# Layer-norm application moved from the Scalar engine to the Vector engine, with per-half signalling to the transposes and a reordered Vector prologue

A Trainium2 kernel in raw Bass, reviewed for correctness before it was run.

## The reference

~~~python
import numpy as np
import jax
import jax.numpy as jnp
def _softmax(x, axis=-1):
    return jax.nn.softmax(x, axis=axis)
def _gelu(x):
    return jax.nn.gelu(x, approximate=True)
def _silu(x):
    return jax.nn.silu(x)
def _sigmoid(x):
    return jax.nn.sigmoid(x)
def _layernorm(x, axis=-1, eps=1e-05):
    m = jnp.mean(x, axis=axis, keepdims=True)
    v = jnp.var(x, axis=axis, keepdims=True)
    return (x - m) / jnp.sqrt(v + eps)
def _scatter_add(tgt, idx, src, axis=0):
    return tgt.at[idx].add(src)
def _segment_sum(src, seg, n):
    return jax.ops.segment_sum(src, seg, n)
kernel_name = 'mk_flamingo_gated_d1_seqx_r8_09de60'
def setup_inputs(seed: int=0):
    np.random.seed(seed)
    _w = jnp.asarray
    def _rec_inputs():
        import jax
        import jax.numpy as jnp
        _rk = jax.random.key(seed)
        x = -0.000125 + 0.9999 * jax.random.normal(jax.random.fold_in(_rk, 1), (8, 256, 256), jnp.float32)
        _lenS = 256 - jax.random.randint(jax.random.fold_in(_rk, 7), (8,), 0, max(1, 256 // 4) + 1, jnp.int32)
        _lenS2 = 64 - jax.random.randint(jax.random.fold_in(_rk, 8), (8,), 0, max(1, 64 // 4) + 1, jnp.int32)
        _ctx_2048P = jax.random.normal(jax.random.fold_in(_rk, 11), (8, 16, 256), jnp.float32)
        _ctx_2048c = jax.random.dirichlet(jax.random.fold_in(_rk, 511), 0.3 * jnp.ones((16,), jnp.float32), (8, 64))
        _ctx_2048t = jnp.einsum('bsk,bkd->bsd', _ctx_2048c, _ctx_2048P)
        _ctx_2048t = _ctx_2048t * jax.lax.rsqrt(jnp.mean(jnp.square(_ctx_2048t)) + 1e-12) * 0.953939
        ctx_2048 = 0.00222621 + 0.99962 * (_ctx_2048t + 0.3 * jax.random.normal(jax.random.fold_in(_rk, 611), (8, 64, 256), jnp.float32))
        itok_Sx4_0_63 = jax.random.randint(jax.random.fold_in(_rk, 12), (256, 4), 0, 64, jnp.int32)
        _g = jax.random.normal(jax.random.fold_in(_rk, 9001), (2, 1), jnp.float32)
        _g = jnp.sign(_g) * jnp.maximum(jnp.abs(_g), 1.0) + (_g == 0) * 1.0
        g_xattn = _g[0]
        g_ffn = _g[1]
        return (x, ctx_2048, itok_Sx4_0_63, g_xattn, g_ffn)
    x, ctx_2048, itok_Sx4_0_63, g_xattn, g_ffn = _rec_inputs()
    def _L0_xattn_setup():
        import math
        import jax, jax.numpy as jnp
        import numpy as np
        B, S, D, N, K, TOPK = (4, 512, 256, 64, 4, 2)
        key = jax.random.key(seed)
        k0, k1, k2, k3, k4 = jax.random.split(key, 5)
        token_states = jax.random.normal(k0, (B, S, D), dtype=jnp.float32)
        set_states = jax.random.normal(k1, (B, N, D), dtype=jnp.float32)
        desc_router = jax.random.normal(k2, (N, D), dtype=jnp.float32)
        token_to_sets = jax.random.randint(k3, (S, K), 0, N)
        bound = 1.0 / math.sqrt(D)
        W_q = jax.random.uniform(k4, (D, D), jnp.float32, -bound, bound)
        b_q = jnp.zeros((D,), jnp.float32)
        return {'token_states': token_states, 'set_states': set_states, 'desc_router': desc_router, 'W_q': W_q, 'b_q': b_q, 'token_to_sets': token_to_sets}
    _L0_xattn_all = _L0_xattn_setup()
    _L0_xattn_in = {k: v for k, v in _L0_xattn_all.items() if k in ('desc_router', 'W_q', 'b_q')}
    del _L0_xattn_all
    def _L0_ffn_setup():
        import jax, jax.numpy as jnp
        import numpy as np
        BLOCK_SIZE = 32
        HIDDEN_SIZE = 256
        MLP_DIM = 2048
        NVFP4_LUT = jnp.array([0.0, 0.5, 1.0, 1.5, 2.0, 3.0, 4.0, 6.0, 0.0, -0.5, -1.0, -1.5, -2.0, -3.0, -4.0, -6.0], dtype=jnp.float32)
        def dequant_nvfp4(W_packed, scales, block=BLOCK_SIZE):
            N = W_packed.shape[0]
            low = W_packed & 15
            high = W_packed >> 4 & 15
            idx = jnp.stack([low, high], axis=-1).reshape(N, -1)
            vals = NVFP4_LUT[idx]
            K = vals.shape[1]
            vals = vals.reshape(N, K // block, block) * scales[:, :, None]
            return vals.reshape(N, K)
        key = jax.random.key(seed)
        ks = jax.random.split(key, 7)
        x = jax.random.normal(ks[0], (4, 32, HIDDEN_SIZE), dtype=jnp.float32)
        gate_W_packed = jax.random.randint(ks[1], (MLP_DIM, HIDDEN_SIZE // 2), 0, 32, dtype=jnp.int32)
        gate_scales = jax.random.uniform(ks[2], (MLP_DIM, HIDDEN_SIZE // BLOCK_SIZE), dtype=jnp.float32) * 0.1 + 0.001
        up_W_packed = jax.random.randint(ks[3], (MLP_DIM, HIDDEN_SIZE // 2), 0, 32, dtype=jnp.int32)
        up_scales = jax.random.uniform(ks[4], (MLP_DIM, HIDDEN_SIZE // BLOCK_SIZE), dtype=jnp.float32) * 0.1 + 0.001
        down_W_packed = jax.random.randint(ks[5], (HIDDEN_SIZE, MLP_DIM // 2), 0, 32, dtype=jnp.int32)
        down_scales = jax.random.uniform(ks[6], (HIDDEN_SIZE, MLP_DIM // BLOCK_SIZE), dtype=jnp.float32) * 0.1 + 0.001
        return {'x': x, 'gate_W_packed': gate_W_packed, 'gate_scales': gate_scales, 'up_W_packed': up_W_packed, 'up_scales': up_scales, 'down_W_packed': down_W_packed, 'down_scales': down_scales}
    _L0_ffn_all = _L0_ffn_setup()
    _L0_ffn_in = {k: v for k, v in _L0_ffn_all.items() if k in ('gate_W_packed', 'gate_scales', 'up_W_packed', 'up_scales', 'down_W_packed', 'down_scales')}
    del _L0_ffn_all
    return {'x': x, 'ctx_2048': ctx_2048, 'itok_Sx4_0_63': itok_Sx4_0_63, 'g_xattn': g_xattn, 'g_ffn': g_ffn, 'L0_xattn_desc_router': _L0_xattn_in['desc_router'], 'L0_xattn_W_q': _L0_xattn_in['W_q'], 'L0_xattn_b_q': _L0_xattn_in['b_q'], 'L0_ffn_gate_W_packed': _L0_ffn_in['gate_W_packed'], 'L0_ffn_gate_scales': _L0_ffn_in['gate_scales'], 'L0_ffn_up_W_packed': _L0_ffn_in['up_W_packed'], 'L0_ffn_up_scales': _L0_ffn_in['up_scales'], 'L0_ffn_down_W_packed': _L0_ffn_in['down_W_packed'], 'L0_ffn_down_scales': _L0_ffn_in['down_scales']}
def reference(x, ctx_2048, itok_Sx4_0_63, g_xattn, g_ffn, L0_xattn_desc_router, L0_xattn_W_q, L0_xattn_b_q, L0_ffn_gate_W_packed, L0_ffn_gate_scales, L0_ffn_up_W_packed, L0_ffn_up_scales, L0_ffn_down_W_packed, L0_ffn_down_scales):
    import jax
    import jax.numpy as jnp
    def _L0_xattn_ref(token_states, set_states, desc_router, W_q, b_q, token_to_sets):
        import math
        import jax, jax.numpy as jnp
        import numpy as np
        B, S, D, N, K, TOPK = (4, 512, 256, 64, 4, 2)
        batch, seq_len, d = token_states.shape
        num_sets = set_states.shape[1]
        scale = 1.0 / math.sqrt(d)
        q = jnp.einsum('bsd,ed->bse', token_states, W_q) + b_q
        scores = jnp.einsum('bse,ne->bsn', q, desc_router) * scale
        valid = token_to_sets >= 0
        mask = ((token_to_sets[:, :, None] == jnp.arange(num_sets)[None, None, :]) & valid[:, :, None]).any(axis=1)
        neg_inf = jnp.array(-jnp.inf, scores.dtype)
        scores = jnp.where(mask[None, :, :], scores, neg_inf)
        topk_vals, topk_idx = jax.lax.top_k(scores, TOPK)
        b_i = jnp.arange(batch)[:, None, None]
        s_i = jnp.arange(seq_len)[None, :, None]
        scores = jnp.full_like(scores, neg_inf).at[b_i, s_i, topk_idx].set(topk_vals)
        weights = jax.nn.softmax(scores, axis=-1)
        return jnp.einsum('bsn,bnd->bsd', weights, set_states)
    def _L0_ffn_ref(x, gate_W_packed, gate_scales, up_W_packed, up_scales, down_W_packed, down_scales):
        import jax, jax.numpy as jnp
        import numpy as np
        BLOCK_SIZE = 32
        HIDDEN_SIZE = 256
        MLP_DIM = 2048
        NVFP4_LUT = jnp.array([0.0, 0.5, 1.0, 1.5, 2.0, 3.0, 4.0, 6.0, 0.0, -0.5, -1.0, -1.5, -2.0, -3.0, -4.0, -6.0], dtype=jnp.float32)
        def dequant_nvfp4(W_packed, scales, block=BLOCK_SIZE):
            N = W_packed.shape[0]
            low = W_packed & 15
            high = W_packed >> 4 & 15
            idx = jnp.stack([low, high], axis=-1).reshape(N, -1)
            vals = NVFP4_LUT[idx]
            K = vals.shape[1]
            vals = vals.reshape(N, K // block, block) * scales[:, :, None]
            return vals.reshape(N, K)
        B, S, H = x.shape
        xt = x.reshape(B * S, H)
        Wg = dequant_nvfp4(gate_W_packed, gate_scales)
        Wu = dequant_nvfp4(up_W_packed, up_scales)
        Wd = dequant_nvfp4(down_W_packed, down_scales)
        gate = jnp.einsum('th,nh->tn', xt, Wg)
        up = jnp.einsum('th,nh->tn', xt, Wu)
        gelu = jnp.tanh(0.7978845608028654 * (gate + 0.044715 * gate ** 3)) * gate * 0.5 + gate * 0.5
        inter = gelu * up
        out = jnp.einsum('tn,hn->th', inter, Wd)
        return out.reshape(B, S, H)
    x = x + jnp.tanh(g_xattn[0]) * _L0_xattn_ref(_layernorm(x, axis=-1), ctx_2048, L0_xattn_desc_router, L0_xattn_W_q, L0_xattn_b_q, itok_Sx4_0_63)
    x = x + jnp.tanh(g_ffn[0]) * _L0_ffn_ref(_layernorm(x, axis=-1), L0_ffn_gate_W_packed, L0_ffn_gate_scales, L0_ffn_up_W_packed, L0_ffn_up_scales, L0_ffn_down_W_packed, L0_ffn_down_scales)
    return x
_drawn_inputs = setup_inputs
def setup_inputs(seed=0):
    import zlib
    import numpy as np
    out = dict(_drawn_inputs(seed))
    spreads = {'L0_xattn_b_q': (0.0, 0.1)}
    factors = {}
    for name, (base, spread) in spreads.items():
        noise = np.random.default_rng([zlib.crc32(name.encode()), seed]).standard_normal(out[name].shape)
        drawn = base * np.exp(spread * noise) if base else spread * noise
        out[name] = jnp.asarray(drawn.astype(out[name].dtype))
    for name, factor in factors.items():
        out[name] = (out[name] * factor).astype(out[name].dtype)
    return out
~~~

## The kernel before

This version passed the check below.

Parts that the change does not touch are left out, as marked.

~~~python
from contextlib import ExitStack
import concourse.bass as bass
from concourse import mybir
ALU = mybir.AluOpType
ACT = mybir.ActivationFunctionType
F32 = mybir.dt.float32
F32R = mybir.dt.float32r
F16 = mybir.dt.float16
I32 = mybir.dt.int32
U32 = mybir.dt.uint32
U8 = mybir.dt.uint8
F8E5 = mybir.dt.float8e5
P = 128
LN_EPS = 1e-5
MASKED = -3.0e38
GELU_CUBIC = 0.044715
GELU_SCALE = 0.7978845608028654
LOW_NIBBLES = 0x0F0F0F0F
CODE_BITS = 0x8E8E8E8E - (1 << 32)
FP4_SHIFT = 16384.0
def build_program(
    nc: bass.Bass,
# ... lines 23 to 37 left out
):
    BATCH, SEQ, D = x.shape
    SETS = ctx_sets.shape[1]
    PICKS = token_sets.shape[1]
    MLP = gate_packed.shape[0]
    KT = D // P
    TILES = BATCH * SEQ // P
    CT = 4
    CHUNKS = TILES // CT
    TOK = CT * P
    HALVES = SEQ // P
    CB = CT // HALVES
    ST = HALVES * P
    UNITS = MLP // P
    CODES = 3 * D // 2
    WU = 3 * D
    BLK = 32
    SU = WU // BLK
    PG = 2
    PRING = 4
    RING = 2
    SCORE_SCALE = float(D) ** -0.5
    assert KT == 2 and HALVES == 2 and UNITS % RING == 0 and down_packed.shape[0] == D
    LEAD = 2
    DECODE_LEAD = 3
    COMPACT_LEAD = 4
    LAG = 2
    (STATS_1, CENTER_1, TURN_1, SCORE, WEIGH, SPREAD, TURN_PROBS, ATTEND, STATS_2, CENTER_2,
     TURN_2) = range(11)
    SEQ_BEGIN = (0, 4)
    AT_OUT = (12, 15)
# ... lines 69 to 71 left out
    with ExitStack() as stack:
        def sb(name, shape, dt=F32):
            return stack.enter_context(nc.sbuf_tensor(name, shape, dt))
        def psum(name, shape):
            return stack.enter_context(nc.psum_tensor(name, shape, F32))
        def sem(name):
            return stack.enter_context(nc.semaphore(name))
        x_sb = sb("x_sb", [P, TILES, D])
        ctx_sb = sb("ctx_sb", [SETS, BATCH, D])
        tok_sb = sb("tok_sb", [P, HALVES, PICKS], I32)
        router_sb = sb("router_sb", [SETS, D])
        bq_sb = sb("bq_sb", [P, KT])
        router_t = sb("router_t", [P, KT, SETS])
        score_w = sb("score_w", [P, KT, SETS])
        iota_i = sb("iota_i", [P, SETS], I32)
        iota_f = sb("iota_f", [P, SETS])
        allowed = sb("allowed", [P, HALVES, SETS])
        score_bias = sb("score_bias", [P, HALVES, SETS])
        gates_in = sb("gates_in", [P, 2])
        gates = sb("gates", [P, 2])
        half_gate = sb("half_gate", [P, 2])
        ident = sb("ident", [P, P])
        minus_half = sb("minus_half", [P, HALVES])
        stats = sb("stats", [P, CB, HALVES, 6])
        mean_var = sb("mean_var", [P, CB, HALVES, 2])
        var_eps = sb("var_eps", [P, CB, HALVES])
        rstd = sb("rstd", [P, CB, HALVES])
        shift = sb("shift", [P, CB, HALVES])
        normed = sb("normed", [P, CB, HALVES, D])
        ln1_t = sb("ln1_t", [P, CB, KT, ST])
        scores = sb("scores", [P, CB, HALVES, SETS])
        top8 = sb("top8", [P, CB, HALVES, 8])
        top8_at = sb("top8_at", [P, CB, HALVES, 8], U32)
        top2_at = sb("top2_at", [P, CB, HALVES, 2])
        lead = sb("lead", [P, CB, HALVES])
        lead_tanh = sb("lead_tanh", [P, CB, HALVES])
        w_first = sb("w_first", [P, CB, HALVES])
        w_second = sb("w_second", [P, CB, HALVES])
        probs_a = sb("probs_a", [P, HALVES, SETS])
        probs_b = sb("probs_b", [P, HALVES, SETS])
        probs = sb("probs", [P, CB, HALVES, SETS])
        probs_t = sb("probs_t", [SETS, CB, ST])
        out_t = sb("out_t", [P, KT, TOK])
# ... lines 115 to 152 left out
        router_turned = sem("router_turned")
        router_copied = sem("router_copied")
        score_w_done = sem("score_w_done")
        score_w_copied = sem("score_w_copied")
        gates_ready = sem("gates_ready")
        compacted = sem("compacted")
        lined_up = sem("lined_up")
        unpacked = sem("unpacked")
        scaled = sem("scaled")
        unit_turned = sem("unit_turned")
        hi_stored = sem("hi_stored")
        lo_stored = sem("lo_stored")
        attn = sem("attn")
        var_ready = sem("var_ready")
        rstd_ready = sem("rstd_ready")
        shift_ready = sem("shift_ready")
        normed_ready = sem("normed_ready")
        ln1_turned = sem("ln1_turned")
        ln1_copied = sem("ln1_copied")
        scores_done = sem("scores_done")
        scores_read = sem("scores_read")
        lead_ready = sem("lead_ready")
        lead_tanh_ready = sem("lead_tanh_ready")
        probs_ready = sem("probs_ready")
        probs_turned = sem("probs_turned")
        probs_copied = sem("probs_copied")
        attended = sem("attended")
        x_updated = sem("x_updated")
        ln2_turned = sem("ln2_turned")
        xt_hi_ready = sem("xt_hi_ready")
        xt_lo_ready = sem("xt_lo_ready")
# ... lines 184 to 197 left out
        def turned_unit(u):
            return (gate_ps, up_ps, misc_ps)[min(u, LEAD)]
        def next_sequences(c, n, stage):
            return [(c + 1) * CB + i for i in range(CB) if c + 1 < CHUNKS and n == SEQ_BEGIN[i] + stage]
        LN_COUNT = {(0, 0): 1, (1, 0): 2, (0, 1): 3, (1, 1): 4}
        for c in range(CHUNKS):
            for n in range(UNITS):
                for ln, stage in ((0, STATS_1), (1, STATS_2)):
                    for b in next_sequences(c, n, stage):
                        LN_COUNT[b, ln] = len(LN_COUNT) + 1
        block = stack.enter_context(nc.Block())
        @block.sync
        def _(sp):
            def load_x(b0, b1, done):
                t = slice(b0 * HALVES, b1 * HALVES)
                sp.dma_start(x_sb[:, t, :], x_v[:, t, :]).then_inc(done, 16)
            def load_packed(g):
                at = g * PG % PRING
                ring = slice(at, at + PG)
                units = slice(g * PG * P, (g + 1) * PG * P)
                if g * PG >= PRING:
                    sp.wait_ge(compacted, (g + 1) * PG - PRING)
                for m, src in ((0, gate_packed), (1, up_packed)):
                    sp.dma_start(packed[:, ring, m * P:(m + 1) * P],
                                 src[units, :].rearrange("(u p) j -> p u j", p=P)).then_inc(packed_loaded[g], 16)
                half = P // 2
                for a in range(KT):
# ... lines 225 to 227 left out
            def load_scales(u0, u1, done):
                rows = slice(u0 * P, u1 * P)
                for m, src in ((0, gate_scales), (1, up_scales)):
                    sp.dma_start(scales_sb[:, u0:u1, m * D // BLK:(m + 1) * D // BLK],
                                 src[rows, :].rearrange("(u p) b -> p u b", p=P)).then_inc(done, 16)
                q = P // BLK
                for a in range(KT):
# ... lines 235 to 254 left out
            for b in range(2 * CHUNKS):
                sp.wait_ge(out_ready, b + 1)
                t = slice(b * HALVES, (b + 1) * HALVES)
                sp.dma_start(out_v[:, t, :], x_sb[:, t, :]).then_inc(stored, 16)
            sp.wait_ge(stored, 16 * 2 * CHUNKS)
        @block.gpsimd
        def _(pool):
            pool.dma_start(tok_sb[:, :, :], token_sets.rearrange("(h p) k -> p h k", p=P)).then_inc(tokens_loaded, 16)
            pool.memset(ident[:, :], 0.0).then_inc(ident_made, 1)
            pool.iota(iota_i[:, :], [[1, SETS]], base=0, channel_multiplier=0).then_inc(iota_made, 1)
            pool.wait_ge(ident_made, 1)
            pool.affine_select(out=ident[:, :], in_=ident[:, :], compare_op=ALU.not_equal, fill=1.0, base=0,
                               pattern=[[-1, P]], channel_multiplier=1).then_inc(ident_made, 1)
            pool.memset(minus_half[:, :], -0.5).then_inc(minus_half_made, 1)
            pool.wait_ge(mask_made, 1)
            pool.tensor_tensor(hits[:, 0:2], hits[:, 0:2], hits[:, 2:4], ALU.add).then_inc(mask_made, 1)
            def scale_unit(u):
                if u == 0:
                    pool.wait_ge(scales_loaded, 16 * 4)
                if u == PRING:
                    pool.wait_ge(scales_rest_loaded, 16 * 4)
                pool.wait_ge(unpacked, u + 1)
                if u >= 2:
                    pool.wait_ge(unit_turned, u - 1)
                q = P // BLK
                codes = code_bits[:, u % 2, :].bitcast(F8E5).rearrange("p (g i b k) -> p g i b k", i=2, b=q, k=BLK // 2)
                w = w_nat[:, u % 2, :].rearrange("p (g i b k) -> p g i b k", i=2, b=q, k=BLK // 2)
                s = (scales_sb[:, u, :].rearrange("p (g b) -> p g b", b=q).unsqueeze(3)
                     .to_broadcast([P, WU // P, q, BLK // 2]))
                for i in range(2):
                    pool.tensor_tensor(w[:, :, i], codes[:, :, i], s, ALU.mult).then_inc(scaled, 1)
            def root(b, ln):
                pool.wait_ge(var_ready, LN_COUNT[b, ln])
                if (b, ln) == (0, 0):
                    pool.wait_ge(minus_half_made, 1)
                if b >= CB or ln > 0:
                    pool.wait_ge(normed_ready, LN_COUNT[(b, 0) if ln else (b - CB, 1)])
                pool.tensor_tensor(rstd[:, b % CB, :], var_eps[:, b % CB, :], minus_half[:, :],
                                   ALU.pow).then_inc(rstd_ready, 1)
            def low_part(s):
                pool.wait_ge(inter_hi, s + 1)
                if s >= 2:
                    pool.wait_ge(down_done, s - 1)
                pool.tensor_tensor(act_lo[:, s % 2, :], act[:, s % RING, :],
                                   act_hi[:, s % RING, :].bitcast(F32), ALU.subtract).then_inc(inter_lo, 1)
            root(0, 0)
            pool.wait_ge(mask_made, 2)
            pool.tensor_tensor(allowed[:, :, :], hits[:, 0], hits[:, 1], ALU.add).then_inc(mask_made, 1)
            root(1, 0)
            scale_unit(0)
            scale_unit(1)
            root(0, 1)
            root(1, 1)
            scale_unit(2)
            for c in range(CHUNKS):
                for n in range(UNITS):
                    if c * UNITS + n >= 1:
                        low_part(c * UNITS + n - 1)
                    if c == 0 and n + DECODE_LEAD < UNITS:
                        scale_unit(n + DECODE_LEAD)
                    for b in next_sequences(c, n, STATS_1):
                        root(b, 0)
                    for b in next_sequences(c, n, STATS_2):
                        root(b, 1)
            low_part(CHUNKS * UNITS - 1)
        @block.scalar
        def _(sc):
# ... lines 322 to 324 left out
            sc.activation(router_t[:, :, :], acc_ps[:, 0, 0:KT * SETS].rearrange("p (k n) -> p k n", k=KT),
                          ACT.Copy).then_inc(router_copied, 1)
            def compact(u):
                if u % PG == 0:
                    sc.wait_ge(packed_loaded[u // PG], 16 * 4)
                if u >= 2:
                    sc.wait_ge(unpacked, u - 1)
                sc.activation(code_bytes[:, u % 2, :].bitcast(U8),
                              packed[:, u % PRING, :].bitcast(U8).rearrange("p (j b) -> p j b", b=4)[:, :, 0],
                              ACT.Copy).then_inc(compacted, 1)
            def unit_high(u):
                sc.wait_ge(unit_turned, u + 1)
                for b in range(2):
                    sc.activation(w_hi[:, u, b * WU // 2:(b + 1) * WU // 2], turned_unit(u)[:, b, 0:WU // 2],
                                  ACT.Copy, scale=FP4_SHIFT).then_inc(hi_stored, 1)
            def normalise(b, ln):
                sc.wait_ge(shift_ready, LN_COUNT[b, ln])
                if b >= CB or ln > 0:
                    if ln > 0:
                        sc.wait_ge(ln1_turned, b + 1)
                    else:
                        sc.wait_ge(ln2_turned, b - CB + 1)
                for h in range(HALVES):
                    into, src = normed[:, b % CB, h, :], x_sb[:, b * HALVES + h, :]
                    if ln > 0:
                        into = into.rearrange("p (k i j) -> p k i j", k=KT, i=2)
                        src = src.rearrange("p (k j i) -> p k i j", k=KT, i=2)
                    i = sc.activation(into, src, ACT.Identity,
                                      bias=shift[:, b % CB, h:h + 1], scale=rstd[:, b % CB, h:h + 1])
                i.then_inc(normed_ready, 1)
            def half(b):
                return misc_ps[:, b % CB, :].rearrange("p (k t) -> p k t", k=KT)
            def ln1_out(b):
                sc.wait_ge(ln1_turned, b + 1)
                sc.activation(ln1_t[:, b % CB, :, :], half(b), ACT.Copy).then_inc(ln1_copied, 1)
            def lead_out(b):
                sc.wait_ge(lead_ready, b + 1)
                sc.activation(lead_tanh[:, b % CB, :], lead[:, b % CB, :], ACT.Tanh, scale=0.5).then_inc(lead_tanh_ready, 1)
            def probs_out(b):
                sc.wait_ge(probs_turned, b + 1)
                sc.activation(probs_t[:, b % CB, :], misc_ps[0:SETS, b % CB, 0:ST], ACT.Copy).then_inc(probs_copied, 1)
            def ln2_high(b):
                sc.wait_ge(ln2_turned, b + 1)
                at = b % CB * ST
                sc.activation(xt_hi[:, b // CB, :, at:at + ST], half(b), ACT.Copy).then_inc(xt_hi_ready, 1)
            def acc_out(c):
# ... lines 371 to 373 left out
                for a in range(KT):
                    sc.activation(out_t[:, a, :], acc_ps[:, a, :], ACT.Copy, scale=gates[:, 1:2]).then_inc(acc_copied, 1)
            def square(s):
                sc.wait_ge(gate_done, s + 1)
                if s >= RING:
                    sc.wait_ge(inter_lo, s - RING + 1)
                sc.activation(act[:, s % RING, :], gate_ps[:, s % 2, :], ACT.Square).then_inc(squared, 1)
                if s >= 2:
                    sc.wait_ge(inter_done, s - 1)
                sc.activation(half_gu[:, s % 2, :], gate_ps[:, s % 2, :], ACT.Copy, scale=0.5).then_inc(halved, 1)
            def tanh(s):
                sc.wait_ge(cubic_done, s + 1)
                sc.activation(act[:, s % RING, :], act[:, s % RING, :], ACT.Tanh,
                              scale=2.0 * GELU_SCALE * GELU_CUBIC).then_inc(tanh_done, 1)
            def high_part(s):
                sc.wait_ge(inter_done, s + 1)
                if s >= RING:
                    sc.wait_ge(down_done, s - RING + 1)
                sc.activation(act_hi[:, s % RING, :], act[:, s % RING, :], ACT.Copy).then_inc(inter_hi, 1)
            normalise(0, 0)
            normalise(1, 0)
            sc.wait_ge(small_loaded, 16 * 3)
            sc.activation(gates[:, :], gates_in[:, :], ACT.Tanh).then_inc(gates_ready, 1)
            sc.wait_ge(score_w_done, 1)
            sc.activation(score_w[:, :, :], acc_ps[:, 1, 0:KT * SETS].rearrange("p (k n) -> p k n", k=KT),
                          ACT.Copy).then_inc(score_w_copied, 1)
            ln1_out(0)
            compact(0)
            ln1_out(1)
            compact(1)
            for b in range(CB):
                lead_out(b)
            unit_high(0)
            for b in range(CB):
                probs_out(b)
            compact(2)
            unit_high(1)
            for b in range(CB):
                normalise(b, 1)
            for b in range(CB):
                ln2_high(b)
            compact(3)
            for c in range(CHUNKS):
                for n in range(UNITS):
                    s = c * UNITS + n
                    if c == 0 and LEAD <= n + 1 < UNITS:
                        unit_high(n + 1)
                    square(s)
                    for b in next_sequences(c, n, WEIGH):
                        lead_out(b)
                    if s >= 1:
                        high_part(s - 1)
                    for b in next_sequences(c, n, CENTER_1):
                        normalise(b, 0)
                    for b in next_sequences(c, n, CENTER_2):
                        normalise(b, 1)
                    for b in next_sequences(c, n, TURN_1):
                        ln1_out(b)
                    for b in next_sequences(c, n, TURN_PROBS):
                        probs_out(b)
                    for b in next_sequences(c, n, TURN_2):
                        ln2_high(b)
                    tanh(s)
                    if c > 0 and n == LAG - 1:
                        acc_out(c - 1)
                    if c == 0 and n + COMPACT_LEAD < UNITS:
                        compact(n + COMPACT_LEAD)
            high_part(CHUNKS * UNITS - 1)
            acc_out(CHUNKS - 1)
        @block.vector
        def _(dve):
# ... lines 445 to 448 left out
            def after(done):
                dve.wait_ge(attn, reached[done])
            def tile_stats(b, ln):
                if ln > 0:
                    dve.wait_ge(x_updated, b + 1)
                elif b < CB:
                    dve.wait_ge(x_loaded[b], 16)
                elif b == CB:
                    dve.wait_ge(x_rest_loaded, 16)
                for h in range(HALVES):
                    i = dve.bn_stats(stats[:, b % CB, h, :], x_sb[:, b * HALVES + h, :])
                mark(("stats", b, ln), i)
            def aggregate(b, ln):
                after(("stats", b, ln))
                for h in range(HALVES):
                    i = dve.bn_aggr(mean_var[:, b % CB, h, :], stats[:, b % CB, h, :])
                mark(("mean_var", b, ln), i)
            def add_eps(b, ln):
                after(("mean_var", b, ln))
                dve.tensor_scalar(var_eps[:, b % CB, :], mean_var[:, b % CB, :, 1], LN_EPS, None,
                                  ALU.add).then_inc(var_ready, 1)
            def center(b, ln):
                q = b % CB
                dve.wait_ge(rstd_ready, LN_COUNT[b, ln])
                dve.scalar_tensor_tensor(shift[:, q, :], mean_var[:, q, :, 0], -1.0, rstd[:, q, :],
                                         ALU.mult, ALU.mult).then_inc(shift_ready, 1)
            def read_scores(b):
                q = b % CB
                dve.wait_ge(scores_done, b + 1)
                dve.scalar_tensor_tensor(
                    scores[:, q, :, :].rearrange("p h n -> p (h n)"), misc_ps[:, q, 0:HALVES * SETS], SCORE_SCALE,
                    score_bias[:, :, :].rearrange("p h n -> p (h n)"), ALU.mult, ALU.add).then_inc(scores_read, 1)
            def find_top(b):
                dve.wait_ge(scores_read, b + 1)
                for h in range(HALVES):
                    i = dve.max(top8[:, b % CB, h, :], scores[:, b % CB, h, :])
                mark(("top8", b), i)
            def find_lead(b):
                q = b % CB
                after(("top8", b))
                dve.tensor_tensor(lead[:, q, :], top8[:, q, :, 0], top8[:, q, :, 1], ALU.subtract).then_inc(lead_ready, 1)
            def find_where(b):
                q = b % CB
# ... lines 492 to 499 left out
            def weigh(b):
                q = b % CB
                dve.wait_ge(lead_tanh_ready, b + 1)
                dve.tensor_scalar(w_first[:, q, :], lead_tanh[:, q, :], 1.0, half_gate[:, 0:1], ALU.add, ALU.mult)
                mark(("weights", b), dve.tensor_scalar(w_second[:, q, :], lead_tanh[:, q, :], half_gate[:, 1:2],
                                                       half_gate[:, 0:1], ALU.mult, ALU.add))
            def spread(b):
                q = b % CB
                after(("weights", b))
                for h in range(HALVES):
                    dve.tensor_scalar(probs_a[:, h, :], iota_f[:, :], top2_at[:, q, h, 0:1], w_first[:, q, h:h + 1],
                                      ALU.is_equal, ALU.mult)
                    i = dve.tensor_scalar(probs_b[:, h, :], iota_f[:, :], top2_at[:, q, h, 1:2],
                                          w_second[:, q, h:h + 1], ALU.is_equal, ALU.mult)
                mark(("spread", b), i)
            def join(b):
                after(("spread", b))
                dve.tensor_tensor(probs[:, b % CB, :, :], probs_a[:, :, :], probs_b[:, :, :],
                                  ALU.add).then_inc(probs_ready, 1)
            def tiles(b):
                return x_sb[:, b * HALVES:(b + 1) * HALVES, :].rearrange("p t d -> p (t d)")
            def add_attention(b):
                dve.wait_ge(attended, b + 1)
                dve.tensor_tensor(tiles(b), misc_ps[:, b % CB, :], tiles(b), ALU.add).then_inc(x_updated, 1)
            def ln2_low(b):
                dve.wait_ge(xt_hi_ready, b + 1)
                at = b % CB * ST
                dve.tensor_tensor(xt_lo[:, b // CB, :, at:at + ST],
                                  misc_ps[:, b % CB, :].rearrange("p (k t) -> p k t", k=KT),
                                  xt_hi[:, b // CB, :, at:at + ST].bitcast(F32), ALU.subtract).then_inc(xt_lo_ready, 1)
            def add_output(b):
                dve.wait_ge(out_turned, b + 1)
                dve.tensor_tensor(tiles(b), misc_ps[:, b % CB, :], tiles(b), ALU.add).then_inc(out_ready, 1)
            def unpack(u, stage):
                both = nibbles[:, :, :, :].rearrange("p g i j -> p (g i j)")
                words = code_bytes[:, u % 2, :].rearrange("p (g j) -> p g j", g=WU // P)
                if stage == 0:
                    dve.wait_ge(compacted, u + 1)
                    if u > 0:
                        dve.wait_ge(unpacked, u)
                    dve.tensor_scalar(nibbles[:, :, 0, :], words, LOW_NIBBLES, None, ALU.bitwise_and)
                    dve.tensor_scalar(nibbles[:, :, 1, :], words, 4, LOW_NIBBLES,
                                      ALU.logical_shift_right, ALU.bitwise_and).then_inc(lined_up, 1)
                elif stage == 1:
                    dve.wait_ge(lined_up, 2 * u + 1)
                    dve.scalar_tensor_tensor(both, both, 3, both, ALU.logical_shift_left,
                                             ALU.bitwise_or).then_inc(lined_up, 1)
                else:
                    dve.wait_ge(lined_up, 2 * u + 2)
                    if u >= 2:
# ... lines 550 to 552 left out
            def unit_low(u):
                dve.wait_ge(hi_stored, 2 * (u + 1))
                for b in range(2):
                    part = slice(b * WU // 2, (b + 1) * WU // 2)
                    dve.scalar_tensor_tensor(w_lo[:, u, part], turned_unit(u)[:, b, 0:WU // 2], FP4_SHIFT,
                                             w_hi[:, u, part].bitcast(F32), ALU.mult,
                                             ALU.subtract).then_inc(lo_stored, 1)
            def cubic(s):
                dve.wait_ge(halved, s + 1)
                a = act[:, s % RING, :]
                dve.scalar_tensor_tensor(a, a, 1.0 / GELU_CUBIC, half_gu[:, s % 2, :], ALU.add,
                                         ALU.mult).then_inc(cubic_done, 1)
            def gate_up(s):
                dve.wait_ge(up_done, s + 1)
                dve.wait_ge(cubic_done, s + 1)
                h = half_gu[:, s % 2, :]
                dve.tensor_tensor(h, up_ps[:, s % 2, :], h, ALU.mult).then_inc(gated_up, 1)
            def combine(s):
                dve.wait_ge(tanh_done, s + 1)
                dve.wait_ge(gated_up, s + 1)
                a = act[:, s % RING, :]
                dve.scalar_tensor_tensor(a, a, 1.0, half_gu[:, s % 2, :], ALU.add, ALU.mult).then_inc(inter_done, 1)
            tile_stats(0, 0)
            dve.wait_ge(iota_made, 1)
# ... lines 577 to 591 left out
            dve.wait_ge(mask_made, 3)
            dve.tensor_scalar(allowed[:, :, :], allowed[:, :, :], 0.5, MASKED, ALU.is_lt, ALU.mult).then_inc(mask_made, 1)
            dve.wait_ge(mask_made, 4)
            dve.wait_ge(score_w_copied, 1)
            cb = acc_ps[:, 1, KT * SETS:(KT + 1) * SETS].unsqueeze(1).to_broadcast([P, HALVES, SETS])
            mark("score_bias", dve.scalar_tensor_tensor(score_bias[:, :, :], cb, SCORE_SCALE, allowed[:, :, :],
                                                        ALU.mult, ALU.add))
            for stage in range(3):
                unpack(0, stage)
            after("score_bias")
            dve.wait_ge(gates_ready, 1)
            for i, sign in enumerate((0.5, -0.5)):
                dve.tensor_scalar(half_gate[:, i:i + 1], gates[:, 0:1], sign, None, ALU.mult)
            read_scores(0)
            find_top(0)
            unpack(1, 0)
            find_lead(0)
            find_where(0)
            read_scores(1)
            top_two(0)
            find_top(1)
            weigh(0)
            find_lead(1)
            find_where(1)
            spread(0)
            top_two(1)
            join(0)
            unpack(1, 1)
            weigh(1)
            unpack(1, 2)
            spread(1)
            join(1)
            unit_low(0)
            add_attention(0)
            unpack(2, 0)
            tile_stats(0, 1)
            unpack(2, 1)
            aggregate(0, 1)
            add_attention(1)
            add_eps(0, 1)
            tile_stats(1, 1)
            center(0, 1)
            aggregate(1, 1)
            unpack(2, 2)
            add_eps(1, 1)
            unit_low(1)
            center(1, 1)
            ln2_low(0)
            ln2_low(1)
            for c in range(CHUNKS):
                for n in range(UNITS):
                    s = c * UNITS + n
                    ahead = n + DECODE_LEAD if c == 0 and n + DECODE_LEAD < UNITS else None
                    def attention(*parts):
                        for stage, part, *ln in parts:
                            for b in next_sequences(c, n, stage):
                                part(b, *ln)
                    if c == 0 and LEAD <= n + 1 < UNITS:
                        unit_low(n + 1)
                    attention((CENTER_1, center, 0), (CENTER_2, center, 1), (STATS_1, tile_stats, 0),
                              (STATS_2, tile_stats, 1), (WEIGH, find_where), (SPREAD, spread))
                    if ahead:
                        unpack(ahead, 0)
                    cubic(s)
                    attention((STATS_1, aggregate, 0), (STATS_2, aggregate, 1), (WEIGH, top_two), (SPREAD, join))
                    if ahead:
                        unpack(ahead, 1)
                    gate_up(s)
                    attention((STATS_1, add_eps, 0), (STATS_2, add_eps, 1), (WEIGH, weigh), (SCORE, read_scores),
                              (ATTEND, add_attention), (TURN_2, ln2_low))
                    if ahead:
                        unpack(ahead, 2)
                    attention((SCORE, find_top),)
                    combine(s)
# ... lines 666 to 671 left out
        def _(pe):
# ... lines 673 to 677 left out
                                     ident[0:SETS, 0:SETS])
                i.then_inc(router_turned, 1)
            def fold_router():
                pe.wait_ge(router_copied, 1)
                pe.wait_ge(wq_loaded, 16)
                for k in range(KT):
                    for e in range(KT):
                        pe.matmul(acc_ps[:, 1, k * SETS:(k + 1) * SETS], wq_sb[:, e, k * P:(k + 1) * P],
                                  router_t[:, e, :], start=(e == 0), stop=(e == KT - 1))
                pe.wait_ge(bq_spread, 1)
                for e in range(KT):
                    i = pe.matmul(acc_ps[:, 1, KT * SETS:(KT + 1) * SETS], bq_wide[:, e, :], router_t[:, e, :],
                                  start=(e == 0), stop=(e == KT - 1))
                i.then_inc(score_w_done, 1)
            def turn_normed(b, ln, done):
                pe.wait_ge(normed_ready, LN_COUNT[b, ln])
                for k in range(KT):
                    for h in range(HALVES):
                        at = k * ST + h * P
                        i = pe.transpose(misc_ps[:, b % CB, at:at + P], normed[:, b % CB, h, k * P:(k + 1) * P], ident[:, :])
                i.then_inc(done, 1)
            def score(b):
                pe.wait_ge(ln1_copied, b + 1)
                if b == 0:
                    pe.wait_ge(score_w_copied, 1)
                for h in range(HALVES):
                    for k in range(KT):
                        i = pe.matmul(misc_ps[:, b % CB, h * SETS:(h + 1) * SETS], ln1_t[:, b % CB, k, h * P:(h + 1) * P],
                                      score_w[:, k, :], start=(k == 0), stop=(k == KT - 1))
                i.then_inc(scores_done, 1)
            def turn_probs(b):
                pe.wait_ge(probs_ready, b + 1)
                for h in range(HALVES):
# ... lines 711 to 722 left out
            def turn_unit(u):
                pe.wait_ge(scaled, 2 * (u + 1))
                for i6 in range(WU // P):
                    b, at = divmod(i6 * P, WU // 2)
                    into = turned_unit(u)[:, b, at:at + P]
                    if i6 < 2 * KT:
                        into = into.rearrange("p (i j) -> p j i", i=2)
                    i = pe.transpose(into, w_nat[:, u % 2, i6 * P:(i6 + 1) * P], ident[:, :])
                i.then_inc(unit_turned, 1)
            def unit_copied(u):
                pe.wait_ge(hi_stored, 2 * (u + 1))
                pe.wait_ge(lo_stored, 2 * (u + 1))
            def project(c, n, m, into, done):
                first, last = True, (KT - 1, 2)
                for k in range(KT):
                    w = slice(m * D + k * P, m * D + (k + 1) * P)
                    for j, (wt, xt) in enumerate(((w_hi, xt_hi), (w_hi, xt_lo), (w_lo, xt_hi))):
                        i = pe.matmul(into, wt[:, n, w], xt[:, c, k, :], start=first, stop=(k, j) == last)
                        first = False
                i.then_inc(done, 1)
            def down(s):
# ... lines 744 to 747 left out
                for part in range(3):
                    if part == 2:
                        pe.wait_ge(inter_lo, s + 1)
                    for a in range(KT):
                        wt = w_lo if part == 1 else w_hi
                        h = act_lo[:, s % 2, :] if part == 2 else act_hi[:, s % RING, :]
                        i = pe.matmul(acc_ps[:, a, :], wt[:, n, 2 * D + a * P:2 * D + (a + 1) * P], h,
                                      start=(n == 0 and part == 0), stop=(n == UNITS - 1 and part == 2))
# ... lines 756 to 768 left out
            for b in range(CB):
                turn_normed(b, 0, ln1_turned)
            for b in range(CB):
                score(b)
# ... lines 773 to 778 left out
            for b in range(CB):
                turn_normed(b, 1, ln2_turned)
            for c in range(CHUNKS):
                pe.wait_ge(xt_lo_ready, CB * (c + 1))
                for n in range(UNITS):
# ... lines 784 to 794 left out
                    left = None
                    for stage, run, done in (
                        (TURN_1, lambda b: turn_normed(b, 0, ln1_turned), ln1_copied),
                        (SCORE, score, scores_read),
                        (TURN_PROBS, turn_probs, probs_copied),
                        (ATTEND, attend, x_updated),
                        (TURN_2, lambda b: turn_normed(b, 1, ln2_turned), xt_lo_ready),
                    ):
                        for b in next_sequences(c, n, stage):
                            if c == 0:
                                unit_copied(min(n + LEAD - 1, UNITS - 1))
                            elif stage == TURN_1:
                                pe.wait_ge(out_ready, CB * (c - 1))
                            run(b)
# ... lines 809 to 825 left out
_INS = ["x", "ctx_2048", "itok_Sx4_0_63", "g_xattn", "g_ffn", "L0_xattn_desc_router", "L0_xattn_W_q", "L0_xattn_b_q",
        "L0_ffn_gate_W_packed", "L0_ffn_gate_scales", "L0_ffn_up_W_packed", "L0_ffn_up_scales",
        "L0_ffn_down_W_packed", "L0_ffn_down_scales"]
_OUTS = [((8, 256, 256), "float32")]
def kernel(**inputs):
# ... lines 831 to 836 left out
    for name in _INS:
        a = _np.ascontiguousarray(inputs[name])
        arrays[f"in_{name}_dram"] = a
        args.append(nc.dram_tensor(f"in_{name}_dram", a.shape, _mybir.dt.from_np(a.dtype), kind="ExternalInput").ap())
    for i, (shape, dtype) in enumerate(_OUTS):
        dt = _mybir.dt.from_np(_np.dtype(dtype))
        args.append(nc.dram_tensor(f"out_{i}_dram", shape, dt, kind="ExternalOutput").ap())
# ... lines 844 to 848 left out
~~~

## The change

The change takes the normalise step off the Scalar engine. The Vector engine's `center` now writes `normed` directly as `(x - mean) * rstd`, one `tensor_scalar` per half, so the `shift` tile and its semaphore disappear. `normed_ready` counts halves, which lets the Tensor engine transpose the first half while the second is still being normalised. In the Vector prologue, unpacking unit 1 moves behind the routing work so that both probability tiles are ready sooner.

~~~diff
--- before.py
+++ after.py
@@ -95,9 +95,8 @@
         stats = sb("stats", [P, CB, HALVES, 6])
         mean_var = sb("mean_var", [P, CB, HALVES, 2])
         var_eps = sb("var_eps", [P, CB, HALVES])
         rstd = sb("rstd", [P, CB, HALVES])
-        shift = sb("shift", [P, CB, HALVES])
         normed = sb("normed", [P, CB, HALVES, D])
         ln1_t = sb("ln1_t", [P, CB, KT, ST])
         scores = sb("scores", [P, CB, HALVES, SETS])
         top8 = sb("top8", [P, CB, HALVES, 8])
@@ -164,9 +163,8 @@
         lo_stored = sem("lo_stored")
         attn = sem("attn")
         var_ready = sem("var_ready")
         rstd_ready = sem("rstd_ready")
-        shift_ready = sem("shift_ready")
         normed_ready = sem("normed_ready")
         ln1_turned = sem("ln1_turned")
         ln1_copied = sem("ln1_copied")
         scores_done = sem("scores_done")
@@ -287,9 +285,9 @@
                 pool.wait_ge(var_ready, LN_COUNT[b, ln])
                 if (b, ln) == (0, 0):
                     pool.wait_ge(minus_half_made, 1)
                 if b >= CB or ln > 0:
-                    pool.wait_ge(normed_ready, LN_COUNT[(b, 0) if ln else (b - CB, 1)])
+                    pool.wait_ge(normed_ready, HALVES * LN_COUNT[(b, 0) if ln else (b - CB, 1)])
                 pool.tensor_tensor(rstd[:, b % CB, :], var_eps[:, b % CB, :], minus_half[:, :],
                                    ALU.pow).then_inc(rstd_ready, 1)
             def low_part(s):
                 pool.wait_ge(inter_hi, s + 1)
@@ -336,23 +334,8 @@
                 sc.wait_ge(unit_turned, u + 1)
                 for b in range(2):
                     sc.activation(w_hi[:, u, b * WU // 2:(b + 1) * WU // 2], turned_unit(u)[:, b, 0:WU // 2],
                                   ACT.Copy, scale=FP4_SHIFT).then_inc(hi_stored, 1)
-            def normalise(b, ln):
-                sc.wait_ge(shift_ready, LN_COUNT[b, ln])
-                if b >= CB or ln > 0:
-                    if ln > 0:
-                        sc.wait_ge(ln1_turned, b + 1)
-                    else:
-                        sc.wait_ge(ln2_turned, b - CB + 1)
-                for h in range(HALVES):
-                    into, src = normed[:, b % CB, h, :], x_sb[:, b * HALVES + h, :]
-                    if ln > 0:
-                        into = into.rearrange("p (k i j) -> p k i j", k=KT, i=2)
-                        src = src.rearrange("p (k j i) -> p k i j", k=KT, i=2)
-                    i = sc.activation(into, src, ACT.Identity,
-                                      bias=shift[:, b % CB, h:h + 1], scale=rstd[:, b % CB, h:h + 1])
-                i.then_inc(normed_ready, 1)
             def half(b):
                 return misc_ps[:, b % CB, :].rearrange("p (k t) -> p k t", k=KT)
             def ln1_out(b):
                 sc.wait_ge(ln1_turned, b + 1)
@@ -389,10 +372,8 @@
                 sc.wait_ge(inter_done, s + 1)
                 if s >= RING:
                     sc.wait_ge(down_done, s - RING + 1)
                 sc.activation(act_hi[:, s % RING, :], act[:, s % RING, :], ACT.Copy).then_inc(inter_hi, 1)
-            normalise(0, 0)
-            normalise(1, 0)
             sc.wait_ge(small_loaded, 16 * 3)
             sc.activation(gates[:, :], gates_in[:, :], ACT.Tanh).then_inc(gates_ready, 1)
             sc.wait_ge(score_w_done, 1)
             sc.activation(score_w[:, :, :], acc_ps[:, 1, 0:KT * SETS].rearrange("p (k n) -> p k n", k=KT),
@@ -408,10 +389,8 @@
                 probs_out(b)
             compact(2)
             unit_high(1)
             for b in range(CB):
-                normalise(b, 1)
-            for b in range(CB):
                 ln2_high(b)
             compact(3)
             for c in range(CHUNKS):
                 for n in range(UNITS):
@@ -422,12 +401,8 @@
                     for b in next_sequences(c, n, WEIGH):
                         lead_out(b)
                     if s >= 1:
                         high_part(s - 1)
-                    for b in next_sequences(c, n, CENTER_1):
-                        normalise(b, 0)
-                    for b in next_sequences(c, n, CENTER_2):
-                        normalise(b, 1)
                     for b in next_sequences(c, n, TURN_1):
                         ln1_out(b)
                     for b in next_sequences(c, n, TURN_PROBS):
                         probs_out(b)
@@ -469,10 +444,19 @@
                                   ALU.add).then_inc(var_ready, 1)
             def center(b, ln):
                 q = b % CB
                 dve.wait_ge(rstd_ready, LN_COUNT[b, ln])
-                dve.scalar_tensor_tensor(shift[:, q, :], mean_var[:, q, :, 0], -1.0, rstd[:, q, :],
-                                         ALU.mult, ALU.mult).then_inc(shift_ready, 1)
+                if ln > 0:
+                    dve.wait_ge(ln1_turned, b + 1)
+                elif b >= CB:
+                    dve.wait_ge(ln2_turned, b - CB + 1)
+                for h in range(HALVES):
+                    into, src = normed[:, q, h, :], x_sb[:, b * HALVES + h, :]
+                    if ln > 0:
+                        into = into.rearrange("p (k i j) -> p k i j", k=KT, i=2)
+                        src = src.rearrange("p (k j i) -> p k i j", k=KT, i=2)
+                    dve.tensor_scalar(into, src, mean_var[:, q, h, 0:1], rstd[:, q, h:h + 1], ALU.subtract,
+                                      ALU.mult).then_inc(normed_ready, 1)
             def read_scores(b):
                 q = b % CB
                 dve.wait_ge(scores_done, b + 1)
                 dve.scalar_tensor_tensor(
@@ -603,25 +587,24 @@
             for i, sign in enumerate((0.5, -0.5)):
                 dve.tensor_scalar(half_gate[:, i:i + 1], gates[:, 0:1], sign, None, ALU.mult)
             read_scores(0)
             find_top(0)
-            unpack(1, 0)
             find_lead(0)
             find_where(0)
             read_scores(1)
             top_two(0)
             find_top(1)
             weigh(0)
             find_lead(1)
+            spread(0)
             find_where(1)
-            spread(0)
+            join(0)
             top_two(1)
-            join(0)
-            unpack(1, 1)
             weigh(1)
-            unpack(1, 2)
             spread(1)
             join(1)
+            for stage in range(3):
+                unpack(1, stage)
             unit_low(0)
             add_attention(0)
             unpack(2, 0)
             tile_stats(0, 1)
@@ -689,11 +672,11 @@
                     i = pe.matmul(acc_ps[:, 1, KT * SETS:(KT + 1) * SETS], bq_wide[:, e, :], router_t[:, e, :],
                                   start=(e == 0), stop=(e == KT - 1))
                 i.then_inc(score_w_done, 1)
             def turn_normed(b, ln, done):
-                pe.wait_ge(normed_ready, LN_COUNT[b, ln])
-                for k in range(KT):
-                    for h in range(HALVES):
+                for h in range(HALVES):
+                    pe.wait_ge(normed_ready, HALVES * (LN_COUNT[b, ln] - 1) + h + 1)
+                    for k in range(KT):
                         at = k * ST + h * P
                         i = pe.transpose(misc_ps[:, b % CB, at:at + P], normed[:, b % CB, h, k * P:(k + 1) * P], ident[:, :])
                 i.then_inc(done, 1)
             def score(b):
~~~

## The check

The check is the build for the chip, then a run in the instruction-level simulator with its race detector on. The run must end, and the outputs must be finite and agree with the reference within bounds. The ways it can end:

A. it passes
B. a data race: two accesses to the same memory (SBUF, PSUM or DRAM) that nothing orders, a PSUM bank conflict among them
C. a semaphore race: a wait that different increments can meet, or an increment or clear that is not ordered with a wait and can change what the wait sees
D. deadlock or hang: instructions wait on each other for ever, whether the build finds the cycle, the simulator stops, or the run times out
E. NaN or inf turns up in an output or on the way
F. wrong values: finite, but they differ from the reference by more than the check allows
G. a read of memory that was never written or still holds another tile's data, or an access out of bounds
H. the build refuses the kernel: no space, an operand or instruction that the hardware rules do not allow, or a check of the builder such as low-precision accumulation
I. the chip stops the program with an error

## The review, before the run

**Counts on `normed_ready`.** Only `center` increments it, twice per (b, ln), and the Vector engine runs in order.
- `LN_COUNT` follows (0,0), (1,0), (0,1), (1,1), then (2,0) at n=0, (3,0) at n=4, (2,1) at n=8 and (3,1) at n=12.
- `center` runs at n=1, 5, 9 and 13, in the same order.
- `HALVES * (LN_COUNT[b, ln] - 1) + h + 1` gives 1, 2 for (0,0), 3, 4 for (1,0) and 5, 6 for (0,1). This is right.
- The pool's `root` waits for `HALVES * LN_COUNT[...]`: 2 for (0,1), 4 for (1,1), 6 for (2,0), 10 for (2,1). Both reads of `rstd` are therefore over before it is rewritten.

**`normed` reuse.** It is written by Vector and read by PE. `center(b, 1)` waits for `ln1_turned >= b + 1`; `center(b, 0)` with b >= CB waits for `ln2_turned >= b - CB + 1`. Both semaphores are raised by the last transpose, which is still the last one with h outermost. Safe.

**Reads inside `center`.**
- `mean_var` is now a pointer scalar, and a same-engine read after write needs a semaphore. `add_eps` has already waited with `after(("mean_var", b, ln))`, and `center` follows it.
- `rstd` comes through `rstd_ready`.
- `x_sb` was either waited for by `tile_stats` (DMA loads) or through `x_updated`.
- The later writes to `x_sb` in `add_attention` and `add_output` are on the same engine and follow the PE chain.

**PSUM bank of `turn_normed`.** The first half may now start one count earlier.
- For ln=1, even that first increment follows `add_attention(b)`, whose completion Vector awaited in `tile_stats`.
- For ln=0 in the main loop, `unit_copied`, `out_ready` and the per-chunk `xt_lo_ready` wait cover the earlier readers; none relied on Scalar's normalise.
- Nothing reads the bank until `done`. The transposes cover disjoint columns and accumulate nothing.

**Orders lost on Scalar.** The removed waits were on `shift_ready`, `ln1_turned` and `ln2_turned`. The remaining Scalar operations carry their own waits, among them `ln1_out`, `lead_out`, `probs_out`, `ln2_high`, `square` (`inter_lo`, `inter_done`) and `compact` (`unpacked`). None is left uncovered.

**Reordered prologue.** This deserves the least trust, because `probs_a` and `probs_b` have one copy.
- `spread(1)` must not overwrite them before `join(0)` has read them. The old interleaved `unpack` waits are gone from between the two. However, `spread(1)` begins with `after(("weights", 1))`, and `weigh(1)` follows `join(0)` in the queue, so `join(0)` is complete.
- `spread(0)` reads `top2_at` from `top_two(0)`, which precedes `weigh(0)`; `after(("weights", 0))` covers it.
- `half_gate` is complete before `weigh(0)`, because `find_top(0)` waits for `scores_read`, raised by a later instruction.
- `nibbles` is guarded by `unpacked` and `lined_up`.

**Deadlock.**
- Pool's `scale_unit(1)` waits for `unpacked >= 2` and stands before `root(0, 1)`. Vector now reaches `unpack(1, 2)` after `join(1)`, but the work in front needs only `scores_done`, `lead_tanh_ready` and its own marks. Scalar's two `lead_out` calls precede `unit_high(0)`.
- `compact(1)` precedes both `lead_out` calls, so `unpack(1, 0)` is fed.
- `center(0, 1)` needs `root(0, 1)`, which needs `add_eps(0, 1)` earlier on Vector and count 2.
- In the loop the new waits name PE work from earlier stages: n=2 or 6 for `ln1_turned`, the previous chunk or the prologue for `ln2_turned`.

**Instruction form.** A `tensor_scalar` with two fp32 pointer scalars is already used in `spread`. The ln=1 view has three free dimensions, as the old activation's did; the source strides are 128, 1, 2 and the output is contiguous. All tiles are fp32.

**Numerics.** Subtracting the mean first is at least as accurate as the old scale and bias. Score spread is about 0.58, so a rounding change near 1e-6 over 2048 tokens has well under a one percent chance of flipping a pick.

Chances: A 93%, B 2%, C 1%, D 1.5%, E 0.3%, F 1%, G 0.2%, H 0.8%, I 0.2%.
Forecast: A

## The result

The version passed the check.

## An earlier try

An earlier version of this change failed with a data race:

~~~text
RaceCondition: Single-core race (core 0)
READ(top2_at) without proper synchronization with prior op WRITE(top2_at) which is DVE instruction #48, but this READ is only synchronized with DVE instructions through #47.
Prior Instruction I-1329 : DVE TensorCopy wait:S[attn]>=11 out=[dt.float32@top2_at_set+4:[[8, 128], [1, 4]]] in=[dt.uint32@top8_at_set+16:[[32, 128], [8, 2], [1, 2]]] 
Current Instruction I-1331 : DVE TensorScalarPtr wait:S[attn]>=12 out=[dt.float32@probs_a_set:[[128, 128], [1, 64]]] in=[dt.float32@iota_f_set:[[64, 128], [1, 64]], dt.float32@top2_at_set+4:[[8, 128], [1, 1]], dt.float32@w_first_set+2:[[4, 128], [1, 1]]] op0=AluOpType.is_equal reverse0=False op1=AluOpType.mult reverse1=False apply_transpose=False is_tensor_scalar_addr=False is_scalar_tensor_tensor=False is_tensor_tensor_scan=False negate_second_output=False 
~~~

From that version to this one:

~~~diff
--- before.py
+++ after.py
@@ -592,20 +592,20 @@
             find_where(0)
             read_scores(1)
             top_two(0)
             find_top(1)
             weigh(0)
             find_lead(1)
             spread(0)
             find_where(1)
             join(0)
+            top_two(1)
             weigh(1)
-            top_two(1)
             spread(1)
             join(1)
             for stage in range(3):
                 unpack(1, stage)
             unit_low(0)
             add_attention(0)
             unpack(2, 0)
             tile_stats(0, 1)
             unpack(2, 1)
~~~

## Which parts matter

Each of these was run through the same check:

- the change without its part at lines 168 to 291 (from `shift_ready = sem("shift_ready")`) of the kernel before: passed the check

## Why

The version holds because every pair of accesses that the change brought closer together still has a semaphore wait between them. One of those orders was missing in the earlier try, and a run decided it.

**`top2_at` in the reordered prologue.** `spread(1)` reads `top2_at` for sequence 1 but waits only on `after(("weights", b))`. That wait covers instructions up to the marked `w_second` write in `weigh(1)`. In the earlier try `weigh(1)` stood before `top_two(1)`, so the copy into `top2_at` came one instruction after the mark. The detector reported the copy as "DVE instruction #48" and the read as "only synchronized with DVE instructions through #47". The offsets fit sequence 1: `top2_at_set+4` and `w_first_set+2`. The checked version puts `top_two(1)` before `weigh(1)`, so the same wait covers the copy, as it does for sequence 0. In the main loop `top_two` follows `cubic(s)` and `weigh` follows `gate_up(s)`, which is the same order.

**`probs_a` and `probs_b`.** They have one copy for both sequences. `spread(1)` overwrites what `join(0)` reads. `join(0)` stands before `weigh(1)`, so `after(("weights", 1))` also covers that read. Moving `weigh(1)` above `join(0)` would remove this cover; not run.

**`normed_ready` towards the transposes.** `center` now increments once per half. `HALVES * (LN_COUNT[b, ln] - 1) + h + 1` gives 1 and 2 for (0,0) and 3 and 4 for (1,0), each reached only when that half is written. With the old `LN_COUNT[b, ln]`, the wait for (1,0) would be met at 2, before either half of sequence 1 was written; not run.

**`rstd` reuse.** The run without the part at lines 168 to 291 kept the old `LN_COUNT[(b, 0) if ln else (b - CB, 1)]` in `root`, and it passed. The doubled count there is therefore not needed for this check. The code shows another order. `root` first waits on `var_ready`, raised by `add_eps(b, ln)` on the Vector engine. The earlier `center` that read that slot of `rstd` now stands before this `add_eps` on the same engine. While the Scalar engine read `rstd`, that order did not follow from Vector's queue alone.

**`normed` reuse.** `center` took over the waits from the removed `normalise`: `ln1_turned >= b + 1` for the second norm, and `ln2_turned >= b - CB + 1` for later sequences. Both are raised by the last transpose, which is still the last after the loops over `h` and `k` were exchanged. Vector's earlier waits in `read_scores` on `scores_done` and in `ln2_low` on `xt_hi_ready` also come after those transposes, so the two waits may be redundant; dropping them was not run.

**`mean_var` as a pointer scalar.** `add_eps` waits on `after(("mean_var", b, ln))` before `center` in the same queue, so the scalar is complete. `rstd` arrives through `rstd_ready`.

**Numbers.** `(x - mean) * rstd` equals the old `x * rstd - mean * rstd` up to rounding, and the check accepted it.

The runs do not test the removal of any single wait or the return of the old transpose count. They show no timing, so whether the move is faster is open. Some declarations and prologue lines are not printed, so for those only the pass speaks.

## On a chip

The simulator pass leaves speed open: the Trainium skill's page on SBUF says that a `tensor_scalar` from SBUF to SBUF can enter a two-port mode that locks GpSimd out of the shared ports, and GpSimd runs `low_part` and `scale_unit` beside the new `center`. No chip run is shown.

## The review in hindsight

The forecast was right. It put the least trust in the reordered prologue, which is where the earlier try had failed. The deciding step was that a wait on `("weights", b)` also covers whatever stands before `weigh(b)` in the Vector queue.

One real gap remains. The line "`spread(0)` reads `top2_at` from `top_two(0)`, which precedes `weigh(0)`" was worked out only for sequence 0. For sequence 1 the review checked `probs_a` and `probs_b` but not `top2_at`, although `top_two(1)` against `weigh(1)` was the order that mattered.

Its step on `rstd`, which rests on the `normed_ready` counts, was right but asked for more than the check needed: "Both reads of `rstd` are therefore over before it is rewritten". The run that kept the old count passed. Reading `root` from its first line shows that `var_ready` already orders the two, now that every printed reader of `rstd` runs on the engine that raises it.

## What to carry to other kernels

When instructions of one engine are reordered, list every operand of each consumer and check that its producer stands at or before the instruction whose semaphore the consumer waits on. A wait on a neighbour's mark covers the marked instruction and earlier ones, not later ones, and the earlier try raced by one instruction. The Trainium skill's page on VectorE says that program order alone does not make a same-engine read after write safe. When work moves to another engine, recompute each wait on its semaphore; some counts may turn out not to be needed, as the doubled one in `root` was not for this check.
